# A change to a kernel

A Trainium2 kernel in raw Bass. Each change is traced through the code before it is run; then its result is given, and at the end why.

## The inputs

From the reference program:

~~~python
kernel_name = 'mk_adj_preln_d2_adj_r2_fb5e5c'
~~~

The reference program's inputs, by name, type and shape:

~~~text
x: float32 [128, 64, 256]
adj: float32 [64, 64]
L0_gnn_Wq: float32 [256, 256]
L0_gnn_Wk: float32 [256, 256]
L0_gnn_Wv: float32 [256, 256]
L1_gnn_w3_w: float32 [256, 512]
L1_gnn_w3_b: float32 [256]
L1_gnn_u3_w: float32 [256, 256]
L1_gnn_u3_b: float32 [256]
L1_gnn_w4_w: float32 [256, 512]
L1_gnn_w4_b: float32 [256]
L1_gnn_w5_w: float32 [256, 512]
L1_gnn_w5_b: float32 [256]
L1_gnn_u5_w: float32 [256, 256]
L1_gnn_u5_b: float32 [256]
~~~

## The kernel

This version passes the check below. Parts that the changes do not touch are left out, as marked.

~~~python
import concourse.bass as bass
from concourse import mybir
from collections import namedtuple
from contextlib import ExitStack
Use = namedtuple("Use", "n prev own")
BY_DVE_SEM, BY_ACT_SEM = 0, 1
def gated_graph_kernel(nc, x, adj, adj_t, wq, wk, wv_t, w3_t, b3, u3_t, bu3, w4_t, b4, w5_t, b5,
                       u5_t, bu5, out):
    f32 = mybir.dt.float32
    f32r = mybir.dt.float32r
    ALU = mybir.AluOpType
    ACT = mybir.ActivationFunctionType
    P = 128
    B, N, D = x.shape
    C = D // P
    Q = 4
    T = Q * P
# ... lines 18 to 28 stand in the diff
                 "norm Y", "adj 5", "adj 0"]
    FEA_END = ["adj 1", "adj 2", "adj 3", "adj 4"]
    BY_ACT = ("step 1", "step 2", "step 3", "step 4")
    def tok_use(names, at, i, n0, act0):
        n, act = n0 + at, act0 + sum(name in BY_ACT for name in names[:at])
        by_act = (BY_ACT_SEM, i * len(BY_ACT), act)
        by_dve = (BY_DVE_SEM, i * (len(TOK_ROUND) - len(BY_ACT)), n - act)
# ... lines 36 to 42 left out
    def use_in_round(name, i):
        if name in TOK_ROUND:
            return tok_use(TOK_ROUND, TOK_ROUND.index(name), i, len(TOK_START), 0)
        return i * len(FEA_ROUND) + (len(FEA_START) + FEA_ROUND.index(name))
# ... lines 47 to 51 left out
    with ctx:
        def sb(name, shape, dt=f32):
            return ctx.enter_context(nc.sbuf_tensor(name, shape, dt))
        def sem(name):
            return ctx.enter_context(nc.semaphore(name))
# ... lines 57 to 59 left out
        adjT = sb("adjT", [P, P])
        mask = sb("mask", [P, Q, P])
# ... lines 62 to 67 left out
        b_z = sb("b_z", [P, C])
        b_c = sb("b_c", [P, C])
# ... lines 70 to 75 stand in the diff
        a_hi = [sb(f"a_hi{s}", [P, C, T], f32r) for s in range(2)]
        a_lo = [sb(f"a_lo{s}", [P, C, T], f32r) for s in range(2)]
        o_s = [sb(f"o_s{s}", [P, Q, D]) for s in range(2)]
# ... lines 79 to 81 left out
        c_s = sb("c_s", [P, C, T])
        d_s = sb("d_s", [P, C, T])
        rh = sb("rh", [P, C, T])
# ... lines 85 to 101 stand in the diff
        vare = [sb(f"vare{n}", [P, Q]) for n in range(2)]
        rstd = [sb(f"rstd{n}", [P, Q]) for n in range(2)]
        shift = [sb(f"shift{n}", [P, Q]) for n in range(2)]
# ... lines 105 to 113 left out
        gate = ctx.enter_context(nc.psum_tensor("gate", [P, C, T], f32))
        cand = ctx.enter_context(nc.psum_tensor("cand", [P, C, T], f32))
# ... lines 116 to 123 stand in the diff
        const_zero, const_ready = sem("const_zero"), sem("const_ready")
        sum3_ready = sem("sum3_ready")
        m_full, w_sum, w_hi_ready, w_lo_ready, bias_ready = (
            sem("m_full"), sem("w_sum"), sem("w_hi_ready"), sem("w_lo_ready"), sem("bias_ready"))
        tok_full, fea_full, fea_taken = sem("tok_full"), sem("fea_full"), sem("fea_taken")
        tok_taken = [sem("tok_taken_dve"), sem("tok_taken_act")]
        r_full, z_full, c_full = sem("r_full"), sem("z_full"), sem("c_full")
        r_ready, z_ready, c_ready = sem("r_ready"), sem("z_ready"), sem("c_ready")
        rh_ready, rh_hi_ready, rh_lo_ready = sem("rh_ready"), sem("rh_hi_ready"), sem("rh_lo_ready")
        diff_ready, prod_ready, upd_ready = sem("diff_ready"), sem("prod_ready"), sem("upd_ready")
        h_hi_ready, a_hi_ready = sem("h_hi_ready"), sem("a_hi_ready")
        h_lo_ready = sem("h_lo_ready")
        h_new_ready = sem("h_new_ready")
        resid_ready = sem("resid_ready")
        bn_ready = [sem("bn_ready0"), sem("bn_ready1")]
        mv_ready = [sem("mv_ready0"), sem("mv_ready1")]
        vare_ready = [sem("vare_ready0"), sem("vare_ready1")]
# ... lines 141 to 149 stand in the diff
        block = ctx.enter_context(nc.Block())
        def graph_pair(q):
            return slice(q * P, (q + 1) * P)
        @block.sync
        def _(sp):
            def load_x(g, s):
                sp.dma_start(x_s[s][:], x_g[g]).then_inc(x_in[s], 16)
# ... lines 157 to 162 stand in the diff
            sp.dma_start(raw["q"].rearrange("p (c n) -> p c n", c=C),
                         wq.rearrange("(c p) n -> p c n", p=P)).then_inc(attn_w_in, 16)
            sp.dma_start(raw["k"].rearrange("p (c n) -> p c n", c=C),
# ... lines 166 to 169 left out
            sp.wait_ge(const_zero, 1)
            for e in range(2):
                part = slice(e * N, (e + 1) * N)
                sp.dma_start(adjT[part, part], adj_t).then_inc(adj_in, 16)
                for q in range(Q):
                    sp.dma_start(mask[part, q, part], adj).then_inc(adj_in, 16)
            for name, src in (("w4", w4_t), ("w3", w3_t), ("w5", w5_t)):
                sp.dma_start(raw[name][:].rearrange("p a (c n) -> p (a c) n", n=D),
                             src.rearrange("(c p) n -> p c n", p=P)).then_inc(gate_w_in, 16)
            for name, src in (("u3", u3_t), ("u5", u5_t)):
                sp.dma_start(raw[name].rearrange("p (c n) -> p c n", c=C),
                             src.rearrange("(c p) n -> p c n", p=P)).then_inc(gate_w_in, 16)
            for n, src in enumerate((b3, bu3, b4, b5, bu5)):
                sp.dma_start(b_in[:, n, :], src).then_inc(bias_in, 16)
            with sp.Fori(0, PAIRS - 1) as i:
# ... lines 185 to 191 stand in the diff
            for s in range(2):
                sp.wait_ge(stored[s], 16 * PAIRS + 16)
        @block.gpsimd
        def _(pool):
            nc.gpsimd.memset(adjT[:], 0.0)
            nc.gpsimd.memset(mask[:], 0.0).then_inc(const_zero, 1)
# ... lines 198 to 206 left out
            def inverse_norm(n):
                pool.wait_ge(fea_taken, 2 * n + 2)
# ... lines 209 to 235 left out
        def _(pe):
# ... lines 237 to 243 left out
            def linear(dst, n, o, hi, lo, start, stop):
                for c in range(C):
                    last = product(dst, weight(n, c, o), (hi[:, c, :], lo[:, c, :]),
# ... lines 247 to 253 left out
            def tok_done(n):
                which, count = n.own
                pe.wait_ge(tok_taken[which], 2 * count + 2)
            def fea_wait(n, b):
                if isinstance(n, int) and n == 0:
                    return
                pe.wait_ge(fea_taken, 2 * n + (b - 1))
            def transpose_hx(g, n):
                pe.wait_ge(hx_ready, Q * (g + 1))
                for c in range(C):
                    tok_wait(n, c)
# ... lines 265 to 273 stand in the diff
            def values(g, n):
                for b in range(2):
                    tok_wait(n, b)
                    for q in range(HQ * b, HQ * b + HQ):
                        for c in range(C):
# ... lines 279 to 295 stand in the diff
                fea_wait(n_fea, 1)
                for q in range(Q):
                    last = nc.tensor.matmul(fea[:, 1, q:q + 1], sq[:, q, :], ones[:], start=True, stop=True)
                last.then_inc(fea_full, 2)
            def weighted_sum(g, n_tok, n_v):
                pe.wait_ge(S_hi_ready, g + 1)
                pe.wait_ge(S_lo_ready, g + 1)
                pe.wait_ge(v_hi_ready, 2 * g + 2)
                tok_done(n_v)
                for b in range(2):
                    tok_wait(n_tok, b)
                    for q in range(HQ * b, HQ * b + HQ):
                        last = product(tok[:, q, :], (S_hi[:, q, :], S_lo[:, q, :]),
                                       (v_hi[:, q, :], v_lo[:, q, :]), True, True)
                    last.then_inc(tok_full, 1)
            def transpose_state(w, o, n):
                pe.wait_ge(upd_ready, 2 * w)
                for b in range(2):
                    tok_wait(n, b)
                    for q in range(HQ * b, HQ * b + HQ):
# ... lines 316 to 326 stand in the diff
                    tok_wait(n, c)
                    for q in range(Q):
                        last = nc.tensor.transpose(tokT[:, c, graph_pair(q)], h0[s][:, q, c * P:(c + 1) * P], ident[:])
                    last.then_inc(tok_full, 1)
            def reset_gate(w, s, n_a):
                pe.wait_ge(h_hi_ready, 2 * w + 2)
# ... lines 333 to 337 left out
                pe.wait_ge(fea_taken, 2 * n_a + 2)
# ... lines 339 to 358 left out
                for o in range(C):
                    linear(cand[:, o, :], "u5", o, rh_hi, rh_lo, False, True).then_inc(c_full, 1)
# ... lines 361 to 367 stand in the diff
                    tok_done(use("step 1"))
                    adjacency(0, t_s, use("adj 1"))
# ... lines 370 to 382 stand in the diff
                    adjacency(0, t_s, use("adj 2"))
# ... lines 384 to 391 stand in the diff
                elif k == 3:
                    if attention:
                        weighted_sum(2 * i + 2, use("sum X"), use("v X"))
                    pe.wait_ge(h_lo_ready, 8 * i + 4)
                    reset_gate(w, s, use("adj 2"))
                    transpose_state(w, o, use("step 3"))
                    update_gate(w, s)
                    tok_done(use("step 3"))
# ... lines 400 to 410 stand in the diff
                    transpose_state(w, o, use("step 4"))
                    update_gate(w, s)
                    tok_done(use("step 4"))
                    adjacency(0, t_s, use("adj 4"))
# ... lines 415 to 422 stand in the diff
                elif k == 5:
                    if attention:
                        weighted_sum(2 * i + 3, use("sum Y"), use("v Y"))
                    pe.wait_ge(h_lo_ready, 8 * i + 8)
                    reset_gate(w, s, use("adj 4"))
                    transpose_state(w, o, use("final 5"))
# ... lines 429 to 450 stand in the diff
                for e in range(C):
                    last = nc.tensor.matmul(gate[:, 0, c * D:(c + 1) * D], raw["q"][:, e * D + c * P:e * D + (c + 1) * P],
                                            raw["k"][:, e * D:(e + 1) * D], start=e == 0, stop=e == C - 1)
            last.then_inc(m_full, 1)
            pe.wait_ge(const_ready, 1)
            n = use_in_start
            transpose_hx(0, n("split x 0"))
            pe.wait_ge(w_lo_ready, 1)
# ... lines 459 to 471 stand in the diff
            adjacency(1, h0[0], n("adj first"))
            pe.wait_ge(w_lo_ready, 4)
            norms(1, n("norm 1"))
# ... lines 475 to 479 left out
            pe.wait_ge(h0_ready, 2 * Q)
            transpose_new(1, 1, n("new 0"))
# ... lines 482 to 487 stand in the diff
                window(i + 1, 0, lambda name: use_in_round(name, i))
            for k in (1, 2, 3, 4):
# ... lines 490 to 493 left out
        def _(act):
            def copy(dst, src):
                return nc.scalar.activation(dst, src, ACT.Copy)
            def tok_wait(n, b):
                act.wait_ge(tok_full, 2 * n.n + (b + 1))
            def fea_wait(n, b):
                act.wait_ge(fea_full, 2 * n + (b + 1))
# ... lines 501 to 529 stand in the diff
                for c in range(C):
                    act.wait_ge(upd_ready, 2 * w + (c - 1))
                    copy(h_hi[o][:, c, :], h[o][:, c, :]).then_inc(h_hi_ready, 1)
            def take_tok(n):
                for b in range(2):
                    tok_wait(n, b)
                    copy(t_s[:, HQ * b:HQ * b + HQ, :], tok[:, HQ * b:HQ * b + HQ, :]).then_inc(tok_taken[BY_ACT_SEM], 1)
# ... lines 537 to 546 stand in the diff
                    nc.scalar.activation(r_s[:, c, :], gate[:, c, :], ACT.Sigmoid,
                                         bias=b_r[:, c:c + 1]).then_inc(r_ready, 1)
            def split_rh(w):
                for c in range(C):
                    act.wait_ge(rh_ready, 2 * w + (c + 1))
                    copy(rh_hi[:, c, :], rh[:, c, :]).then_inc(rh_hi_ready, 1)
            def update_sigmoid(w):
                if not (isinstance(w, int) and w == 0):
                    act.wait_ge(upd_ready, 2 * w)
                for c in range(C):
                    act.wait_ge(z_full, 2 * w + (c + 1))
                    nc.scalar.activation(z_s[:, c, :], gate[:, c, :], ACT.Sigmoid,
                                         bias=b_z[:, c:c + 1]).then_inc(z_ready, 1)
            def candidate_tanh(w):
                for c in range(C):
                    act.wait_ge(c_full, 2 * w + (c + 1))
                    nc.scalar.activation(c_s[:, c, :], cand[:, c, :], ACT.Tanh,
                                         bias=b_c[:, c:c + 1]).then_inc(c_ready, 1)
            def window(i, k, use, attention=True, new=True):
                w, s, o = 6 * i + k, k % 2, 1 - k % 2
                if k == 1:
                    split_state(w, o)
                    reset_sigmoid(w)
                    take_tok(use("step 1"))
# ... lines 571 to 645 stand in the diff
            nc.scalar.activation(fence[:, 3:4], ones[:], ACT.Sigmoid)
# ... lines 647 to 670 stand in the diff
            act.wait_ge(bias_ready, 3)
            split_weight(3, "w5", sum5)
            split_weight(0, "u5", raw["u5"])
            reset_sigmoid(0)
# ... lines 675 to 681 stand in the diff
            with act.Fori(0, PAIRS - 1) as i:
                for k in (1, 2, 3, 4, 5):
# ... lines 684 to 689 left out
        def _(dve):
            def sub(dst, a, b):
                return nc.vector.tensor_tensor(dst, a, b, ALU.subtract)
            def tok_wait(n, b):
                dve.wait_ge(tok_full, 2 * n.n + (b + 1))
            def fea_wait(n, b):
                dve.wait_ge(fea_full, 2 * n + (b + 1))
# ... lines 697 to 700 left out
            def statistics(n, g, s, at):
# ... lines 702 to 705 left out
                for q in range(Q):
                    nc.vector.bn_stats(bn[n][:, q, :], x_s[s][:, q, :]).then_inc(bn_ready[n], 1)
# ... lines 708 to 713 left out
                nc.vector.tensor_scalar(vare[n][:], mv[n][:, :, 1], EPS, None, ALU.add).then_inc(vare_ready[n], 1)
            def shifts(n, g):
# ... lines 716 to 743 stand in the diff
            def take_norm(n):
                fea_wait(n, 1)
                nc.vector.tensor_copy(norm2[:], fea[:, 1, 0:Q]).then_inc(fea_taken, 2)
            def add_attention(g, s, n):
                dve.wait_ge(rnorm_ready, g + 1)
                for q in range(Q):
                    tok_wait(n, q // HQ)
                    last = nc.vector.scalar_tensor_tensor(x_s[s][:, q, :], tok[:, q, :], rnorm[:, q:q + 1],
                                                          x_s[s][:, q, :], ALU.mult, ALU.add)
                    if q % HQ == HQ - 1:
                        last.then_inc(tok_taken[BY_DVE_SEM], 1)
            def split_state(w, o):
                for c in range(C):
                    dve.wait_ge(h_hi_ready, 2 * w + (c + 3))
                    sub(h_lo[o][:, c, :], h[o][:, c, :], h_hi[o][:, c, :]).then_inc(h_lo_ready, 1)
# ... lines 759 to 765 stand in the diff
                    sub(h_lo[s][:, c, :], tokT[:, c, :], h_hi[s][:, c, :]).then_inc(tok_taken[BY_DVE_SEM], 1)
            def add_resid(g, s, n, stores):
                dve.wait_ge(resid_ready, g + 1)
                dve.wait_ge(stored[s], stores * 16 + 16)
                for b in range(2):
                    part = slice(HQ * b, HQ * b + HQ)
                    tok_wait(n, b)
                    nc.vector.tensor_tensor(o_s[s][:, part, :], tok[:, part, :], resid[s][:, part, :],
                                            ALU.add).then_inc(tok_taken[BY_DVE_SEM], 1)
            def update(w, o):
                for c in range(C):
                    dve.wait_ge(c_ready, 2 * w + (c - 1))
                    sub(d_s[:, c, :], c_s[:, c, :], h[o][:, c, :]).then_inc(diff_ready, 1)
                for c in range(C):
                    dve.wait_ge(z_ready, 2 * w + (c - 1))
                    dve.wait_ge(diff_ready, 2 * w + (c - 1))
                    nc.vector.tensor_tensor(d_s[:, c, :], z_s[:, c, :], d_s[:, c, :], ALU.mult).then_inc(prod_ready, 1)
# ... lines 783 to 785 left out
            def reset_state(w, s):
                for c in range(C):
                    dve.wait_ge(r_ready, 2 * w + (c + 1))
                    nc.vector.tensor_tensor(rh[:, c, :], r_s[:, c, :], h[s][:, c, :], ALU.mult).then_inc(rh_ready, 1)
            def split_rh(w):
                for c in range(C):
                    dve.wait_ge(rh_hi_ready, 2 * w + (c + 1))
                    sub(rh_lo[:, c, :], rh[:, c, :], rh_hi[:, c, :]).then_inc(rh_lo_ready, 1)
            def window(i, k, use, attention=True, new=True):
                w, s, o = 6 * i + k, k % 2, 1 - k % 2
                if k == 1:
                    update(w, o)
                    split_state(w, o)
                    dve.wait_ge(h_new_ready, 4 * i + 4)
# ... lines 800 to 802 left out
                    if attention:
                        shifts(0, 2 * i + 2)
# ... lines 805 to 826 stand in the diff
                    update(w, o)
                    if attention:
# ... lines 829 to 833 left out
                    if attention:
                        statistics(1, 2 * i + 2, 0, use("sum X"))
# ... lines 836 to 856 stand in the diff
                        take_norm(use("norm Y"))
# ... lines 858 to 860 left out
                    add_resid(2 * i, 0, use("final 5"), i)
# ... lines 862 to 870 stand in the diff
                    if new:
                        split_a(w + 1, o, 1)
                else:
                    update(w, o)
                    add_resid(2 * i - 1, 1, use("final 0"), i - 1)
# ... lines 876 to 899 stand in the diff
            add_attention(0, 0, n("sum 0"))
# ... lines 901 to 915 stand in the diff
            nc.vector.tensor_tensor(sum5, raw["w5"][:, 0, :], raw["w5"][:, 1, :], ALU.add).then_inc(w_sum, 1)
            dve.wait_ge(bias_in, 16 * 5)
            for dst, (m1, m2) in ((b_r, (2, 1)), (b_z, (0, 1)), (b_c, (3, 4))):
                nc.vector.tensor_tensor(dst[:], b_in[:, m1, :], b_in[:, m2, :], ALU.add).then_inc(bias_ready, 1)
# ... lines 920 to 926 left out
            dve.wait_ge(h_new_ready, 2)
# ... lines 928 to 934 stand in the diff
                for k in (1, 2, 3, 4, 5):
                    window(i, k, lambda name: use_in_round(name, i))
# ... lines 937 to 966 left out
~~~

## The check

Each version is built for the chip and then run in the instruction-level simulator with its race detector on. The run must end, and the outputs must be finite and agree with the reference within bounds. A version can fail by a data race, a semaphore race, a deadlock, NaN or inf, wrong values, a read of memory that it has not written, or a refusal by the build. The simulator fills memory that was never written with NaN and refuses most reads of bytes that still belong to an earlier tile.

## Change 1, to the kernel above

~~~diff
--- before.py
+++ after.py
@@ -18,11 +18,12 @@
     G = B * N // T
     PAIRS = G // 2
     EPS = 1e-5
+    K = 32
+    BL = P // K
     x_g = x.rearrange("b n d -> (b n) d").rearrange("(g q p) d -> g p q d", q=Q, p=P)
     out_g = out.rearrange("b n d -> (b n) d").rearrange("(g q p) d -> g p q d", q=Q, p=P)
     TOK_START = ["split x 0", "v 0", "split x 1", "sum 0", "v 1", "new first", "sum 1", "new 0"]
-    TOK_ROUND = ["step 1", "split x X", "step 2", "v X", "sum X", "step 3", "split x Y", "step 4", "v Y",
-                 "sum Y", "final 5", "new 5", "final 0", "new 0"]
+    TOK_ROUND = ["step 1", "step 2", "v X", "sum X", "step 3", "step 4", "v Y", "sum Y", "final 5", "final 0"]
     TOK_END = ["step 1", "step 2", "step 3", "step 4", "final 5", "final 0"]
     FEA_START = ["q 0", "rel 0", "norm 0", "q 1", "rel 1", "adj first", "norm 1", "adj 0"]
     FEA_ROUND = ["adj 1", "q X", "adj 2", "rel X", "norm X", "adj 3", "q Y", "adj 4", "rel Y",
@@ -70,6 +71,7 @@
         x_s = [sb(f"x_s{s}", [P, Q, D]) for s in range(2)]
         resid = [sb(f"resid{s}", [P, Q, D]) for s in range(2)]
         h0 = [sb(f"h0{s}", [P, Q, D]) for s in range(2)]
+        h0_back = sb("h0_back", [P, BL, K, Q, C])
         h = [sb(f"h{s}", [P, C, T]) for s in range(2)]
         h_hi = [sb(f"h_hi{s}", [P, C, T], f32r) for s in range(2)]
         h_lo = [sb(f"h_lo{s}", [P, C, T], f32r) for s in range(2)]
@@ -85,17 +87,16 @@
         rh_hi = sb("rh_hi", [P, C, T], f32r)
         rh_lo = sb("rh_lo", [P, C, T], f32r)
         hx = sb("hx", [P, Q, D])
+        hx_back = sb("hx_back", [P, BL, Q, C, K])
+        hxT = sb("hxT", [P, C, T])
         hxT_hi = sb("hxT_hi", [P, C, T], f32r)
         hxT_lo = sb("hxT_lo", [P, C, T], f32r)
-        q_s = sb("q_s", [P, 2, C, T], f32r)
-        q_hi, q_lo = q_s[:, 0, :, :], q_s[:, 1, :, :]
+        q_s = sb("q_s", [P, C, T])
         v_hi = sb("v_hi", [P, Q, D], f32r)
         v_lo = sb("v_lo", [P, Q, D], f32r)
         S = sb("S", [P, Q, P])
         S_hi = sb("S_hi", [P, Q, P], f32r)
         S_lo = sb("S_lo", [P, Q, P], f32r)
-        S_sum = sb("S_sum", [P, Q, P])
-        S_aside = sb("S_aside", [P, Q, P])
         sq = sb("sq", [P, Q, P])
         bn = [sb(f"bn{n}", [P, Q, 6]) for n in range(2)]
         mv = [sb(f"mv{n}", [P, Q, 2]) for n in range(2)]
@@ -116,8 +117,13 @@
         tok = ctx.enter_context(nc.psum_tensor("tok", [P, Q, D], f32))
         fea = ctx.enter_context(nc.psum_tensor("fea", [P, C, T], f32))
         tokT = tok[:].rearrange("p (c a) d -> p c (a d)", c=C)
-        feaA = fea[:].rearrange("p c (a h n) -> p (c a) h n", h=2, n=P)
+        feaS = fea[:, 0, :].rearrange("p (q n) -> p q n", n=P)
         HQ = Q // 2
+        hx_trip = nc.dram_tensor("hx_trip", (2, P, Q * D), f32, kind="Internal").ap()
+        h0_trip = nc.dram_tensor("h0_trip", (2, P, Q * D), f32, kind="Internal").ap()
+        hx_b = hx[:].rearrange("p q d -> p (q d)").rearrange("p (b q c f) -> p c b f q", b=BL, q=Q, c=C)
+        h0_m = [t[:].rearrange("p q d -> p (q d)").rearrange("p (m q c) -> p m q c", q=Q, c=C) for t in h0]
+        h0_b = [t.rearrange("p (b f) q c -> p c b f q", b=BL) for t in h0_m]
         attn_w_in, adj_in, gate_w_in, bias_in = sem("attn_w_in"), sem("adj_in"), sem("gate_w_in"), sem("bias_in")
         x_in = [sem("x_in0"), sem("x_in1")]
         stored = [sem("stored0"), sem("stored1")]
@@ -141,9 +147,11 @@
         rstd_ready = [sem("rstd_ready0"), sem("rstd_ready1")]
         shift_ready = [sem("shift_ready0"), sem("shift_ready1")]
         hx_ready, h0_ready = sem("hx_ready"), sem("h0_ready")
-        hxT_hi_ready, q_hi_ready, v_hi_ready = sem("hxT_hi_ready"), sem("q_hi_ready"), sem("v_hi_ready")
-        S_aside_ready, S_ready, S_hi_ready, S_lo_ready = (
-            sem("S_aside_ready"), sem("S_ready"), sem("S_hi_ready"), sem("S_lo_ready"))
+        hxT_hi_ready, v_hi_ready = sem("hxT_hi_ready"), sem("v_hi_ready")
+        hx_out, hx_in, hxT_turned, hxT_lo_ready = sem("hx_out"), sem("hx_in"), sem("hxT_turned"), sem("hxT_lo_ready")
+        hxT_copied = sem("hxT_copied")
+        h0_out, h0_in, h_lo_new = sem("h0_out"), sem("h0_in"), sem("h_lo_new")
+        S_hi_ready, S_lo_ready = sem("S_hi_ready"), sem("S_lo_ready")
         sq_ready = sem("sq_ready")
         rnorm_ready = sem("rnorm_ready")
         fence_done = [sem(f"fence_done{n}") for n in range(3)]
@@ -157,6 +165,20 @@
             def store(g, s, n_final):
                 sp.wait_ge(tok_taken[n_final.own[0]], 2 * n_final.own[1] + 2)
                 sp.dma_start(out_g[g], o_s[s][:]).then_inc(stored[s], 16)
+            def blocks_back(back, trip, done):
+                for b in range(BL):
+                    sp.dma_start(back[b * K:(b + 1) * K].rearrange("t a x y z -> t a (x y z)"),
+                                 trip.rearrange("(a t) (b x) -> b t a x", t=K, b=BL)[b]).then_inc(done, 16)
+            def turn_hx(g, s):
+                sp.wait_ge(hx_ready, Q * (g + 1))
+                sp.dma_start(hx_trip[s], hx[:].rearrange("p q d -> p (q d)")).then_inc(hx_out, 16)
+                sp.wait_ge(hx_out, 16 * (g - 1))
+                blocks_back(hx_back, hx_trip[s], hx_in)
+            def turn_h0(g, s):
+                sp.wait_ge(h0_ready, Q * (g + 1))
+                sp.dma_start(h0_trip[s], h0[s][:].rearrange("p q d -> p (q d)")).then_inc(h0_out, 16)
+                sp.wait_ge(h0_out, 16 * (g - 1))
+                blocks_back(h0_back, h0_trip[s], h0_in)
             for s in range(2):
                 sp.sem_inc(stored[s], 16)
             load_x(0, 0)
@@ -185,7 +207,11 @@
                 for s in range(2):
                     sp.wait_ge(resid_ready, 2 * i + (s + 1))
                     load_x(2 * i + 2 + s, s)
+                turn_hx(2 * i + 2, 0)
+                turn_hx(2 * i + 3, 1)
+                turn_h0(2 * i + 2, 0)
                 store(2 * i, 0, use_in_round("final 5", i))
+                turn_h0(2 * i + 3, 1)
                 store(2 * i + 1, 1, use_in_round("final 0", i))
             store(G - 2, 0, use_in_end("final 5"))
             store(G - 1, 1, use_in_end("final 0"))
@@ -265,9 +291,12 @@
                     for q in range(Q):
                         last = nc.tensor.transpose(tokT[:, c, graph_pair(q)], hx[:, q, c * P:(c + 1) * P], ident[:])
                     last.then_inc(tok_full, 1)
-            def queries(g, n, n_hx):
+            def queries(g, n, n_hx=None):
                 pe.wait_ge(hxT_hi_ready, 2 * g + 2)
-                tok_done(n_hx)
+                if n_hx is not None:
+                    tok_done(n_hx)
+                else:
+                    pe.wait_ge(hxT_lo_ready, 2 * g - 2)
                 for c in range(C):
                     fea_wait(n, c)
                     linear(fea[:, c, :], "m", c, hxT_hi, hxT_lo, True, True).then_inc(fea_full, 1)
@@ -279,17 +308,14 @@
                             last = product(tok[:, q, :], (hxT_hi[:, c, graph_pair(q)], hxT_lo[:, c, graph_pair(q)]),
                                            (W_hi["v"][:, c, :], W_lo["v"][:, c, :]), c == 0, c == C - 1)
                     last.then_inc(tok_full, 1)
-            def scores(g, n, n_q):
-                pe.wait_ge(q_hi_ready, 2 * g + 2)
+            def scores(n, n_q):
                 pe.wait_ge(fea_taken, 2 * n_q + 2)
                 fea_wait(n, 0)
                 fea_wait(n, 1)
                 for q in range(Q):
                     for c in range(C):
-                        nc.tensor.matmul(feaA[:, q, :, :], hxT_hi[:, c, graph_pair(q)], q_s[:, :, c, graph_pair(q)],
-                                         start=c == 0, stop=False, skip_group_check=True)
-                        last = nc.tensor.matmul(feaA[:, q, 0, :], hxT_lo[:, c, graph_pair(q)], q_hi[:, c, graph_pair(q)],
-                                                start=False, stop=c == C - 1, skip_group_check=True)
+                        last = nc.tensor.matmul(feaS[:, q, :], hxT[:, c, graph_pair(q)], q_s[:, c, graph_pair(q)],
+                                                start=c == 0, stop=c == C - 1)
                 last.then_inc(fea_full, 2)
             def norms(g, n_fea):
                 pe.wait_ge(sq_ready, g + 1)
@@ -316,11 +342,11 @@
                         for c in range(C):
                             last = nc.tensor.transpose(tok[:, q, c * P:(c + 1) * P], h[o][:, c, graph_pair(q)], ident[:])
                     last.then_inc(tok_full, 1)
-            def adjacency(c, src, n):
+            def adjacency(c, src, n, in_blocks=False):
                 fea_wait(n, c)
                 for q in range(Q):
-                    last = nc.tensor.matmul(fea[:, c, graph_pair(q)], src[:, q, c * P:(c + 1) * P], adjT[:],
-                                            start=True, stop=True)
+                    state = src[:, :, q, c] if in_blocks else src[:, q, c * P:(c + 1) * P]
+                    last = nc.tensor.matmul(fea[:, c, graph_pair(q)], state, adjT[:], start=True, stop=True)
                 last.then_inc(fea_full, 1)
             def transpose_new(g, s, n):
                 for c in range(C):
@@ -361,7 +387,7 @@
             def window(i, k, use, attention=True, new=True):
                 w, s, o = 6 * i + k, k % 2, 1 - k % 2
                 if k == 1:
-                    tok_done(use_in_round("new 0", i - 1))
+                    pe.wait_ge(h_lo_new, 4 * i + 4)
                     reset_gate(w, s, use_in_round("adj 0", i - 1))
                     transpose_state(w, o, use("step 1"))
                     update_gate(w, s)
@@ -370,13 +396,9 @@
                     candidate_a(w, s)
                     adjacency(1, t_s, use("adj 1"))
                     candidate_rh(w, s)
-                    if attention:
-                        transpose_hx(2 * i + 2, use("split x X"))
                 elif k == 2:
                     pe.wait_ge(h_lo_ready, 8 * i + 2)
                     reset_gate(w, s, use("adj 1"))
-                    if attention:
-                        queries(2 * i + 2, use("q X"), use("split x X"))
                     transpose_state(w, o, use("step 2"))
                     update_gate(w, s)
                     tok_done(use("step 2"))
@@ -384,8 +406,9 @@
                     adjacency(1, t_s, use("adj 2"))
                     candidate_a(w, s)
                     if attention:
-                        scores(2 * i + 2, use("rel X"), use("q X"))
+                        queries(2 * i + 2, use("q X"))
                         values(2 * i + 2, use("v X"))
+                        scores(use("rel X"), use("q X"))
                     candidate_rh(w, s)
                     if attention:
                         norms(2 * i + 2, use("norm X"))
@@ -400,11 +423,7 @@
                     adjacency(0, t_s, use("adj 3"))
                     adjacency(1, t_s, use("adj 3"))
                     candidate_a(w, s)
-                    if attention:
-                        transpose_hx(2 * i + 3, use("split x Y"))
                     candidate_rh(w, s)
-                    if attention:
-                        queries(2 * i + 3, use("q Y"), use("split x Y"))
                 elif k == 4:
                     pe.wait_ge(h_lo_ready, 8 * i + 6)
                     reset_gate(w, s, use("adj 3"))
@@ -415,8 +434,9 @@
                     adjacency(1, t_s, use("adj 4"))
                     candidate_a(w, s)
                     if attention:
-                        scores(2 * i + 3, use("rel Y"), use("q Y"))
+                        queries(2 * i + 3, use("q Y"))
                         values(2 * i + 3, use("v Y"))
+                        scores(use("rel Y"), use("q Y"))
                     candidate_rh(w, s)
                     if attention:
                         norms(2 * i + 3, use("norm Y"))
@@ -429,22 +449,20 @@
                     update_gate(w, s)
                     if new:
                         pe.wait_ge(h0_ready, Q * (2 * i + 3))
-                        transpose_new(2 * i + 2, o, use("new 5"))
-                        adjacency(0, h0[o], use("adj 5"))
+                        adjacency(0, h0_m[o], use("adj 5"), in_blocks=True)
                     candidate_a(w, s)
                     if new:
-                        adjacency(1, h0[o], use("adj 5"))
+                        adjacency(1, h0_m[o], use("adj 5"), in_blocks=True)
                     candidate_rh(w, s)
                 else:
-                    tok_done(use("new 5"))
+                    pe.wait_ge(h_lo_new, 4 * i + 2)
                     reset_gate(w, s, use("adj 5"))
                     transpose_state(w, o, use("final 0"))
                     update_gate(w, s)
                     pe.wait_ge(h0_ready, Q * (2 * i + 2))
-                    transpose_new(2 * i + 1, o, use("new 0"))
-                    adjacency(0, h0[o], use("adj 0"))
+                    adjacency(0, h0_m[o], use("adj 0"), in_blocks=True)
                     candidate_a(w, s)
-                    adjacency(1, h0[o], use("adj 0"))
+                    adjacency(1, h0_m[o], use("adj 0"), in_blocks=True)
                     candidate_rh(w, s)
             pe.wait_ge(attn_w_in, 48)
             for c in range(C):
@@ -459,13 +477,13 @@
             queries(0, n("q 0"), n("split x 0"))
             pe.wait_ge(w_lo_ready, 2)
             values(0, n("v 0"))
-            scores(0, n("rel 0"), n("q 0"))
+            scores(n("rel 0"), n("q 0"))
             transpose_hx(1, n("split x 1"))
             norms(0, n("norm 0"))
             weighted_sum(0, n("sum 0"), n("v 0"))
             queries(1, n("q 1"), n("split x 1"))
             values(1, n("v 1"))
-            scores(1, n("rel 1"), n("q 1"))
+            scores(n("rel 1"), n("q 1"))
             pe.wait_ge(h0_ready, Q)
             transpose_new(0, 0, n("new first"))
             adjacency(0, h0[0], n("adj first"))
@@ -482,6 +500,7 @@
             adjacency(0, h0[1], n("adj 0"))
             candidate_rh(0, 0)
             adjacency(1, h0[1], n("adj 0"))
+            tok_done(n("new 0"))
             with pe.Fori(0, PAIRS - 1) as i:
                 for k in (1, 2, 3, 4, 5):
                     window(i, k, lambda name: use_in_round(name, i))
@@ -501,29 +520,32 @@
             def split_weight(n, name, src):
                 act.wait_ge(w_sum, n)
                 copy(W_hi[name][:].rearrange("p c n -> p (c n)"), src).then_inc(w_hi_ready, 1)
-            def normalise(n, g, s):
+            def normalise(n, g, s, in_blocks=False):
                 act.wait_ge(shift_ready[n], g + 1)
                 dst, done = (hx, hx_ready) if n == 0 else (h0[s], h0_ready)
+                dst_b = hx_b if n == 0 else h0_b[s]
                 for q in range(Q):
-                    nc.scalar.activation(dst[:, q, :], x_s[s][:, q, :], ACT.Relu, bias=shift[n][:, q:q + 1],
+                    out, src = dst[:, q, :], x_s[s][:, q, :]
+                    if in_blocks:
+                        out = dst_b[:, :, :, :, q]
+                        src = src.rearrange("p (c b f) -> p c b f", c=C, b=BL)
+                    nc.scalar.activation(out, src, ACT.Relu, bias=shift[n][:, q:q + 1],
                                          scale=rstd[n][:, q:q + 1]).then_inc(done, 1)
-            def split_hx(n):
+            def split_hx_start(n):
                 for c in range(C):
                     tok_wait(n, c)
+                    copy(hxT[:, c, :], tokT[:, c, :]).then_inc(hxT_copied, 1)
                     copy(hxT_hi[:, c, :], tokT[:, c, :]).then_inc(hxT_hi_ready, 1)
-            def split_q(n):
-                for c in range(C):
-                    fea_wait(n, c)
-                    copy(q_hi[:, c, :], fea[:, c, :]).then_inc(q_hi_ready, 1)
+            def split_hx(g):
+                for c in range(C):
+                    act.wait_ge(hxT_turned, 2 * g + (c - 3))
+                    copy(hxT_hi[:, c, :], hxT[:, c, :]).then_inc(hxT_hi_ready, 1)
             def split_v(n):
                 for b in range(2):
                     tok_wait(n, b)
                     copy(v_hi[:, HQ * b:HQ * b + HQ, :], tok[:, HQ * b:HQ * b + HQ, :]).then_inc(v_hi_ready, 1)
-            def take_S_aside(n):
-                fea_wait(n, 1)
-                copy(S_aside[:], feaA[:, :, 1, :]).then_inc(S_aside_ready, 1)
-            def split_S(g):
-                act.wait_ge(S_ready, g + 1)
+            def split_S(n):
+                act.wait_ge(fea_taken, 2 * n + 2)
                 copy(S_hi[:], S[:]).then_inc(S_hi_ready, 1)
                 nc.scalar.activation(sq[:], S[:], ACT.Square).then_inc(sq_ready, 1)
             def split_state(w, o):
@@ -537,10 +559,14 @@
             def split_a(s, c, n):
                 fea_wait(n, c)
                 copy(a_hi[s][:, c, :], fea[:, c, :]).then_inc(a_hi_ready, 1)
-            def split_new(s, n):
+            def split_new_start(s, n):
                 for c in range(C):
                     tok_wait(n, c)
                     copy(h_hi[s][:, c, :], tokT[:, c, :]).then_inc(h_hi_ready, 1)
+            def split_new(g, s):
+                for c in range(C):
+                    act.wait_ge(h_new_ready, 2 * g + (c + 1))
+                    copy(h_hi[s][:, c, :], h[s][:, c, :]).then_inc(h_hi_ready, 1)
             def reset_sigmoid(w):
                 for c in range(C):
                     act.wait_ge(r_full, 2 * w + (c + 1))
@@ -571,75 +597,70 @@
                     update_sigmoid(w)
                     split_rh(w)
                     if attention:
-                        normalise(0, 2 * i + 2, 0)
+                        normalise(0, 2 * i + 2, 0, in_blocks=True)
                     split_a(o, 0, use("adj 1"))
                     split_a(o, 1, use("adj 1"))
                     candidate_tanh(w)
-                    if attention:
-                        split_hx(use("split x X"))
                 elif k == 2:
                     split_state(w, o)
                     reset_sigmoid(w)
-                    if attention:
-                        split_q(use("q X"))
                     take_tok(use("step 2"))
-                    split_rh(w)
+                    if attention:
+                        split_hx(2 * i + 2)
+                    split_rh(w)
+                    update_sigmoid(w)
                     split_a(o, 0, use("adj 2"))
                     split_a(o, 1, use("adj 2"))
                     if attention:
-                        take_S_aside(use("rel X"))
-                        split_S(2 * i + 2)
                         split_v(use("v X"))
-                    update_sigmoid(w)
+                        split_S(use("rel X"))
                     candidate_tanh(w)
                 elif k == 3:
                     split_state(w, o)
                     reset_sigmoid(w)
                     take_tok(use("step 3"))
                     if attention:
-                        normalise(0, 2 * i + 3, 1)
+                        normalise(0, 2 * i + 3, 1, in_blocks=True)
                     split_rh(w)
                     split_a(o, 0, use("adj 3"))
                     update_sigmoid(w)
                     split_a(o, 1, use("adj 3"))
                     if attention:
-                        split_hx(use("split x Y"))
-                        normalise(1, 2 * i + 2, 0)
+                        normalise(1, 2 * i + 2, 0, in_blocks=True)
                     candidate_tanh(w)
                 elif k == 4:
-                    if attention:
-                        split_q(use("q Y"))
                     split_state(w, o)
                     reset_sigmoid(w)
                     take_tok(use("step 4"))
+                    if attention:
+                        split_hx(2 * i + 3)
                     split_rh(w)
                     update_sigmoid(w)
                     split_a(o, 0, use("adj 4"))
                     split_a(o, 1, use("adj 4"))
                     if attention:
-                        take_S_aside(use("rel Y"))
-                        split_S(2 * i + 3)
                         split_v(use("v Y"))
+                        split_S(use("rel Y"))
                     candidate_tanh(w)
                 elif k == 5:
                     reset_sigmoid(w)
                     split_rh(w)
                     if new:
-                        split_new(o, use("new 5"))
+                        split_new(2 * i + 2, o)
                     update_sigmoid(w)
                     if new:
                         split_a(o, 0, use("adj 5"))
                         split_a(o, 1, use("adj 5"))
                     candidate_tanh(w)
                     if attention:
-                        normalise(1, 2 * i + 3, 1)
+                        normalise(1, 2 * i + 3, 1, in_blocks=True)
                 else:
                     reset_sigmoid(w)
                     split_rh(w)
-                    split_new(o, use("new 0"))
                     update_sigmoid(w)
                     split_a(o, 0, use("adj 0"))
                     split_a(o, 1, use("adj 0"))
+                    split_new(2 * i + 1, o)
                     candidate_tanh(w)
             n = use_in_start
             act.wait_ge(const_zero, 2)
@@ -647,24 +668,20 @@
             normalise(0, 0, 0)
             act.wait_ge(m_full, 1)
             split_weight(0, "m", gate[:, 0, :])
-            split_hx(n("split x 0"))
+            split_hx_start(n("split x 0"))
             act.wait_ge(attn_w_in, 48)
             split_weight(0, "v", raw["v"])
-            split_q(n("q 0"))
             normalise(0, 1, 1)
             split_v(n("v 0"))
-            take_S_aside(n("rel 0"))
-            split_S(0)
-            split_hx(n("split x 1"))
+            split_S(n("rel 0"))
+            split_hx_start(n("split x 1"))
             act.wait_ge(gate_w_in, 16 * 5)
             split_weight(0, "u3", raw["u3"])
             split_weight(1, "w4", sum4)
-            split_q(n("q 1"))
             normalise(1, 0, 0)
             split_v(n("v 1"))
-            take_S_aside(n("rel 1"))
-            split_new(0, n("new first"))
-            split_S(1)
+            split_new_start(0, n("new first"))
+            split_S(n("rel 1"))
             split_a(0, 0, n("adj first"))
             split_a(0, 1, n("adj first"))
             split_weight(2, "wz", sumz)
@@ -675,7 +692,7 @@
             split_rh(0)
             normalise(1, 1, 1)
             update_sigmoid(0)
-            split_new(1, n("new 0"))
+            split_new_start(1, n("new 0"))
             split_a(1, 0, n("adj 0"))
             split_a(1, 1, n("adj 0"))
             candidate_tanh(0)
@@ -716,28 +733,35 @@
                 dve.wait_ge(rstd_ready[n], g + 1)
                 nc.vector.scalar_tensor_tensor(shift[n][:], mv[n][:, :, 0], -1.0, rstd[n][:],
                                                ALU.mult, ALU.mult).then_inc(shift_ready[n], 1)
-            def split_hx(g, n):
+            def split_hx_start(g, n):
                 for c in range(C):
                     tok_wait(n, c)
+                    dve.wait_ge(hxT_copied, 2 * g + (c + 1))
                     dve.wait_ge(hxT_hi_ready, 2 * g + (c + 1))
                     sub(hxT_lo[:, c, :], tokT[:, c, :], hxT_hi[:, c, :]).then_inc(tok_taken[BY_DVE_SEM], 1)
-            def split_q(g, n):
+            def turn(dst, back, c):
+                return nc.vector.transpose(dst[:, c, :].rearrange("p (q a t) -> p a q t", q=Q, a=BL), back)
+            def turn_hx(g):
+                dve.wait_ge(hx_in, 16 * BL * (g - 1))
+                for c in range(C):
+                    turn(hxT, hx_back[:, :, :, c, :], c).then_inc(hxT_turned, 1)
+            def split_hx(g):
+                for c in range(C):
+                    dve.wait_ge(hxT_hi_ready, 2 * g + (c + 1))
+                    sub(hxT_lo[:, c, :], hxT[:, c, :], hxT_hi[:, c, :]).then_inc(hxT_lo_ready, 1)
+            def take_q(n):
                 for c in range(C):
                     fea_wait(n, c)
-                    dve.wait_ge(q_hi_ready, 2 * g + (c + 1))
-                    sub(q_lo[:, c, :], fea[:, c, :], q_hi[:, c, :]).then_inc(fea_taken, 1)
+                    nc.vector.tensor_copy(q_s[:, c, :], fea[:, c, :]).then_inc(fea_taken, 1)
             def split_v(g, n):
                 for b in range(2):
                     part = slice(HQ * b, HQ * b + HQ)
                     tok_wait(n, b)
                     dve.wait_ge(v_hi_ready, 2 * g + (b + 1))
                     sub(v_lo[:, part, :], tok[:, part, :], v_hi[:, part, :]).then_inc(tok_taken[BY_DVE_SEM], 1)
-            def mask_scores(g, n):
+            def mask_scores(n):
                 fea_wait(n, 1)
-                dve.wait_ge(S_aside_ready, g + 1)
-                nc.vector.tensor_tensor(S_sum[:], feaA[:, :, 0, :], S_aside[:], ALU.add).then_inc(fea_taken, 2)
-                dve.wait_ge(fea_taken, 2 * n + 2)
-                nc.vector.tensor_tensor(S[:], S_sum[:], mask[:], ALU.mult).then_inc(S_ready, 1)
+                nc.vector.tensor_tensor(S[:], feaS, mask[:], ALU.mult).then_inc(fea_taken, 2)
             def split_S(g):
                 dve.wait_ge(S_hi_ready, g + 1)
                 sub(S_lo[:], S[:], S_hi[:]).then_inc(S_lo_ready, 1)
@@ -759,7 +783,15 @@
             def split_a(v, s, c):
                 dve.wait_ge(a_hi_ready, 2 * v + (c + 1))
                 sub(a_lo[s][:, c, :], fea[:, c, :], a_hi[s][:, c, :]).then_inc(fea_taken, 1)
-            def take_new(v, s, n):
+            def turn_h0(g, s):
+                dve.wait_ge(h0_in, 16 * BL * (g - 1))
+                for c in range(C):
+                    turn(h[s], h0_back[:, :, :, :, c].rearrange("p a f q -> p a q f"), c).then_inc(h_new_ready, 1)
+            def split_new(v, s):
+                for c in range(C):
+                    dve.wait_ge(h_hi_ready, 2 * v + (c + 1))
+                    sub(h_lo[s][:, c, :], h[s][:, c, :], h_hi[s][:, c, :]).then_inc(h_lo_new, 1)
+            def take_new_start(v, s, n):
                 for c in range(C):
                     dve.wait_ge(h_hi_ready, 2 * v + (c + 1))
                     nc.vector.tensor_copy(h[s][:, c, :], tokT[:, c, :]).then_inc(h_new_ready, 1)
@@ -805,22 +837,23 @@
                     split_rh(w)
                     split_a(w + 1, o, 0)
                     split_a(w + 1, o, 1)
-                    if attention:
-                        split_hx(2 * i + 2, use("split x X"))
                 elif k == 2:
                     update(w, o)
-                    if attention:
-                        split_q(2 * i + 2, use("q X"))
                     split_state(w, o)
+                    if attention:
+                        turn_hx(2 * i + 2)
                     reset_state(w, s)
+                    if attention:
+                        split_hx(2 * i + 2)
                     split_rh(w)
                     split_a(w + 1, o, 0)
                     split_a(w + 1, o, 1)
                     if attention:
-                        mask_scores(2 * i + 2, use("rel X"))
-                        split_S(2 * i + 2)
+                        take_q(use("q X"))
                         statistics(0, 2 * i + 3, 1, i + 2)
                         split_v(2 * i + 2, use("v X"))
+                        mask_scores(use("rel X"))
+                        split_S(2 * i + 2)
                 elif k == 3:
                     if attention:
                         take_norm(use("norm X"))
@@ -836,21 +869,23 @@
                     split_a(w + 1, o, 0)
                     split_a(w + 1, o, 1)
                     if attention:
-                        split_hx(2 * i + 3, use("split x Y"))
                         shifts(1, 2 * i + 2)
                 elif k == 4:
                     update(w, o)
-                    if attention:
-                        split_q(2 * i + 3, use("q Y"))
+                    split_state(w, o)
+                    if attention:
+                        turn_hx(2 * i + 3)
                     reset_state(w, s)
-                    split_rh(w)
-                    split_state(w, o)
+                    if attention:
+                        split_hx(2 * i + 3)
+                    split_rh(w)
                     split_a(w + 1, o, 0)
                     split_a(w + 1, o, 1)
                     if attention:
-                        mask_scores(2 * i + 3, use("rel Y"))
+                        take_q(use("q Y"))
+                        split_v(2 * i + 3, use("v Y"))
+                        mask_scores(use("rel Y"))
                         split_S(2 * i + 3)
-                        split_v(2 * i + 3, use("v Y"))
                 elif k == 5:
                     update(w, o)
                     if attention:
@@ -862,9 +897,10 @@
                     if attention:
                         statistics(1, 2 * i + 3, 1, use("sum Y"))
                     if new:
-                        take_new(w + 1, o, use("new 5"))
+                        turn_h0(2 * i + 2, o)
                     split_rh(w)
                     if new:
+                        split_new(w + 1, o)
                         split_a(w + 1, o, 0)
                     if attention:
                         shifts(1, 2 * i + 3)
@@ -876,24 +912,26 @@
                     dve.wait_ge(h_new_ready, 4 * i + 2)
                     reset_state(w, s)
                     split_rh(w)
-                    take_new(w + 1, o, use("new 0"))
                     split_a(w + 1, o, 0)
                     split_a(w + 1, o, 1)
+                    turn_h0(2 * i + 1, o)
+                    split_new(w + 1, o)
             n = use_in_start
+            dve.sem_inc(h_lo_new, 4)
             statistics(0, 0, 0, 1)
             shifts(0, 0)
             dve.wait_ge(m_full, 1)
             split_weight(1, "m", gate[:, 0, :])
-            split_hx(0, n("split x 0"))
+            split_hx_start(0, n("split x 0"))
             split_weight(2, "v", raw["v"])
             statistics(0, 1, 1, 1)
             shifts(0, 1)
-            split_q(0, n("q 0"))
+            take_q(n("q 0"))
             split_v(0, n("v 0"))
             dve.wait_ge(adj_in, 16 * 2 * (1 + Q))
-            mask_scores(0, n("rel 0"))
+            mask_scores(n("rel 0"))
             split_S(0)
-            split_hx(1, n("split x 1"))
+            split_hx_start(1, n("split x 1"))
             take_norm(n("norm 0"))
             dve.wait_ge(gate_w_in, 16 * 5)
             nc.vector.tensor_tensor(sum4, raw["w4"][:, 0, :], raw["w4"][:, 1, :], ALU.add).then_inc(w_sum, 1)
@@ -901,15 +939,15 @@
             statistics(1, 0, 0, n("sum 0"))
             split_weight(3, "u3", raw["u3"])
             shifts(1, 0)
-            split_q(1, n("q 1"))
+            take_q(n("q 1"))
             split_weight(4, "w4", sum4)
             nc.vector.tensor_tensor(sumz, raw["w3"][:, 0, :], raw["w3"][:, 1, :], ALU.add).then_inc(sum3_ready, 1)
             dve.wait_ge(w_sum, 1)
             dve.wait_ge(sum3_ready, 1)
             sub(sumz, sumz, sum4).then_inc(w_sum, 1)
             split_v(1, n("v 1"))
-            mask_scores(1, n("rel 1"))
-            take_new(0, 0, n("new first"))
+            mask_scores(n("rel 1"))
+            take_new_start(0, 0, n("new first"))
             split_S(1)
             split_a(0, 0, 0)
             split_a(0, 0, 1)
@@ -928,7 +966,7 @@
             reset_state(0, 0)
             shifts(1, 1)
             split_rh(0)
-            take_new(1, 1, n("new 0"))
+            take_new_start(1, 1, n("new 0"))
             split_a(1, 1, 0)
             split_a(1, 1, 1)
             with dve.Fori(0, PAIRS - 1) as i:
~~~

### Trace

1. Hunks in order.
- Constants: K=32 and BL=4 added. TOK_ROUND loses "split x X/Y", "new 5" and "new 0". FEA_START and the printed FEA_ROUND lines are context.
- SBUF: h0_back, hx_back and hxT added; q_s halved to plain f32; S_sum and S_aside removed.
- Views: feaS on fea bank c=0; DRAM hx_trip and h0_trip; blocked views hx_b, h0_m, h0_b.
- Semaphores: hx_out, hx_in, hxT_turned, hxT_lo_ready, hxT_copied, h0_out, h0_in, h_lo_new added; q_hi_ready, S_aside_ready, S_ready removed.
- SP: turn_hx and turn_h0 through DRAM, placed before and between the stores.
- PE: queries gains a second wait; scores uses hxT and q_s; adjacency gains in_blocks; round transposes of hx and new state removed; queries moves later in k==2 and k==4; tok_done("new 0") before the loop.
- ACT: blocked normalise, split_hx from hxT, split_new from h, split_q and take_S_aside removed.
- DVE: turn, take_q, split_new, simpler mask_scores, sem_inc(h_lo_new, 4), reordering.

2. Does the hx layout come back right? With C=2, hx_b puts feature c*128+b*32+f of graph pair q at column b*256+q*64+c*32+f. blocks_back takes columns b*256..b*256+255 of token a*32+t into partition b*32+t, slot a. `turn` transposes 32x32 blocks from [p,a,q,f] to "p (q a t) -> p a q t", so partition b*32+f receives token q*128+a*32+t. That is hxT. The Trainium skill's VectorE page says a DVE transpose works in independent 32x32 blocks, which is what this uses. Layout closes.

3. And h0? The column is m*8+q*2+c with m=b*32+f, so block b is columns b*256 onward; h0_back is [t,a,f,q,c], rearranged to "p a q f". It matches. `state = src[:, :, q, c]` has 128 columns at step 8, holding features c*128+m, so adjacency sees the same matrix as before. Partitions come from dim 0 in every one of these views.

4. DMA counts. For g=2, hx_out reaches 16 and the wait is 16*(g-1)=16; for g=3 it is 32. hx_in gains 64 per turn and the wait is 64*(g-1). Can g=3 increments meet the g=2 wait? turn_hx(3) needs hx_ready 16, from ACT's k=3 normalise, which follows ACT's k=2 `act.wait_ge(hxT_turned, 2 * g + (c - 3))`, values 1 and 2. DVE has passed its g=2 wait by then, and the same chain protects hx and hx_back from overwriting.

5. h_lo_new: sem_inc gives 4. Window 1 at i=0 waits 4i+4=4. k=5 adds 2, and window(1,0) waits 4*1+2=6; k=0 adds 2, and the next k=1 waits 8. These agree. hxT_lo_ready: g=2 waits 2 and g=3 waits 4, at two per group.

6. Start-up writers of hxT: ACT copies it and increments hxT_copied; DVE waits for that before its sub, whose tok_taken releases PE through tok_done(n_hx). hxT for g=1 is written after split_S("rel 0") waited for fea_taken, hence after scores(0) finished. No unwritten read is found there. The masked read of feaS is one PSUM operand with mask in SBUF, which is legal.

7. Tok order. PE uses step 1, step 2, v X, sum X, step 3, step 4, v Y, sum Y, final 5, final 0. That is exactly the new TOK_ROUND.

8. Is fea numbered in the order of use too? The list is `FEA_ROUND = ["adj 1", "q X", "adj 2", "rel X", "norm X", "adj 3", "q Y", "adj 4", "rel Y",` then "norm Y", "adj 5", "adj 0". PE's k==2 now issues adjacency("adj 2") for both c, then candidate_a, then `queries(2 * i + 2, use("q X"))`. The removed lines were the queries that stood before transpose_state("step 2"). So the use order is adj 1, adj 2, q X, rel X, while the numbers say adj 1, q X, adj 2.

9. The numbers at i=0. FEA_START has 8 uses, so fea_taken and fea_full reach 16 before the loop. adj 1 is n=8: PE waits 15 and 16 and proceeds; ACT and DVE take it, and both counts reach 18. adj 2 is n=8+2=10. PE runs `pe.wait_ge(fea_taken, 2 * n + (b - 1))` with b=0, that is fea_taken >= 19.

10. Can anything bring fea_taken from 18 to 19? Its next increments in DVE program order are k=2's split_a(w+1, o, 0), then split_a(..., 1), then take_q.
- split_a waits a_hi_ready, from ACT's split_a(o, 0, use("adj 2")), which waits fea_full >= 2*10+1 = 21.
- fea_full stands at 18. Only PE raises it, and PE is held at adj 2.
- take_q comes after split_a on DVE, and needs queries, which comes after adj 2 on PE.

So PE waits on DVE, DVE on ACT, ACT on PE. attention defaults to True in the Fori windows, so this is the path of the first trip.

11. Could an inserted wait or another engine escape it? The Pool only waits on fea_taken in its printed line. SP raises no fea semaphore. No other printed instruction increments fea_taken, so the cycle does not depend on the schedule. k==4 repeats the mismatch: "q Y" is numbered before "adj 4" but issued after it.

12. Remaining places. SBUF grows by 12 KiB and shrinks by 8 KiB per partition; the total cannot be formed because allocations are left out, and the growth is small. The h0 store order on SP (turn_h0, store, turn_h0, store) follows ACT's k=3 and k=5 normalise, with no cycle of its own.

13. Weighing: layouts, DMA counts, tok numbering and the new ready semaphores hold. The fea numbering does not: FEA_ROUND keeps the old order while queries moved behind adj 2 and adj 4. PE is expected to stop in window 2 of the first trip, at fea_taken >= 19 with 18 reached. No race met earlier was found. The forecast is a deadlock.

Verdict before the run: it deadlocks (chance of passing: 3 in 100).

### Result

The version deadlocked.

~~~text
DeadlockException: Deadlock detected!
simulate(): machine quiescent with 43 timeline(s) still parked — deadlock:
  core 0 I-121: parked on SemWait { wait: SyncWait { sync_type: semaphore, id: 148, ant_name: Some("hx_ready"), wait_mode: sem_ge_reg, wait_value: None, wait_reg: Some("SP_tmp_118") }, receive_overhead_ns: 0 }
  core 0 I-222: parked on SemWait { wait: SyncWait { sync_type: semaphore, id: 142, ant_name: Some("vare_ready0"), wait_mode: sem_ge_reg, wait_value: None, wait_reg: Some("Pool_tmp_219") }, receive_overhead_ns: 35 }
  core 0 I-2284: parked on SemWait { wait: SyncWait { sync_type: semaphore, id: 117, ant_name: Some("fea_full"), wait_mode: sem_ge_reg, wait_value: None, wait_reg: Some("Activation_tmp_2281") }, receive_overhead_ns: 8 }
  core 0 I-3043: parked on SemWait { wait: SyncWait { sync_type: semaphore, id: 134, ant_name: Some("a_hi_ready"), wait_mode: sem_ge_reg, wait_value: None, wait_reg: Some("DVE_tmp_3040") }, receive_overhead_ns: 7 }
  core 0 I-806: parked on SemWait { wait: SyncWait { sync_type: semaphore, id: 118, ant_name: Some("fea_taken"), wait_mode: sem_ge_reg, wait_value: None, wait_reg: Some("PE_tmp_803") }, receive_overhead_ns: 29 }
[cut]
~~~

## Trying a fix

Steps 8 to 10 already found this: I-806 is PE on fea_taken, I-3043 is DVE on a_hi_ready, and I-2284 is the Activation engine on fea_full. FEA_ROUND must follow the new issue order, for X and likewise for Y.

~~~diff
--- before.py
+++ after.py
@@ -27,5 +27,5 @@
     TOK_END = ["step 1", "step 2", "step 3", "step 4", "final 5", "final 0"]
     FEA_START = ["q 0", "rel 0", "norm 0", "q 1", "rel 1", "adj first", "norm 1", "adj 0"]
-    FEA_ROUND = ["adj 1", "q X", "adj 2", "rel X", "norm X", "adj 3", "q Y", "adj 4", "rel Y",
+    FEA_ROUND = ["adj 1", "adj 2", "q X", "rel X", "norm X", "adj 3", "adj 4", "q Y", "rel Y",
                  "norm Y", "adj 5", "adj 0"]
     FEA_END = ["adj 1", "adj 2", "adj 3", "adj 4"]
~~~

At i=0, adj 2 becomes use 9 and waits for fea_taken 17 and 18, which adj 1 supplies; q X is use 10 and follows both split_a calls. The Y half matches too. Twelve names remain, so round bases and memory are unchanged. Remaining risk lies in later stages the deadlock hid: the blocked transposes and DRAM round trips of h0 and of the Y half's hx, and left-out Pool waits. Their printed counts agree, which weighs towards a pass. Chance of passing: 82 in 100.

The patched version passed the check.

The pass confirms that the numbering was the fault; the patched version was not run on a chip. Two names move in each half of `FEA_ROUND`, so the patch cures the fault and keeps the later `queries`, giving up nothing. The X and Y swaps were not tested apart. "follows both split_a calls" holds for `take_q` on DVE; PE's first q X wait, 19, needs one.

## Why change 1 failed

The rule: a use's place in `FEA_ROUND` fixes the counts that its waits ask for, so the list has to match the order in which PE issues the uses. In the earlier passing kernel, PE issued `queries` before "adj 2" and "adj 4", and the same list matched. A chip would hang too (not run): the Trainium skill's page on debugging hangs names an unsatisfiable set of semaphore waits as a cause.

The trace in hindsight. The forecast was right. Steps 8 to 10 decided it, and their numbers recount.

Step 11 is false in "No other printed instruction increments fea_taken": besides `split_a` and `take_q`, `mask_scores` and `take_norm` each carry `then_inc(fea_taken, 2)`. The ones for this trip stand later on DVE's queue than the blocked `split_a`, so the cycle remains. Step 1 has two slips that do not matter here: `queries` already had two waits and gains only an alternative to the second, and the query of Y came to k==4 from k==3. Step 11's claim that Pool only waits rests on one printed line, with most of the Pool body left out.

The patched version keeps the layouts, DMA counts and `h_lo_new` arithmetic of steps 2 to 5, so its pass settles those doubts in the simulator.

To carry over. When a change moves a use of a shared PSUM buffer among its neighbours, compare the list that numbers the uses with the issue order on the producing engine, and compute the first moved wait against the count reached by then.
